# Cross-attention with rotary keys, then a gated sixteen-expert feed-forward layer

A Trainium2 kernel in raw Bass, and a series of changes to it. Each change is traced through the code, then its result is given.

The attention phase walks 32 pairs (four batches times eight head pairs) in eight steps each. While PE scores and attends pair n, it also projects K, Q and V of pair n + 1 and the output of pair n - 1, sharing the two PSUM banks `job_ps`. ACT evacuates, rounds and exponentiates, DVE and Pool form the low parts of operands that are split into an F32R high and low part, and SP moves data between DRAM and SBUF. The FFN phase then runs four chunks of 512 columns over sixteen experts with sigmoid gates, and its first chunk finishes the last attention pair. Within each phase, the order between engines comes from hand-counted semaphores.

## The inputs

The reference program's inputs, by name, type and shape:

~~~text
x: float32 [4, 512, 256]
ctx_1024: float32 [4, 1024, 256]
L0_xattn_cos: float32 [1024, 32]
L0_xattn_sin: float32 [1024, 32]
L0_xattn_ln_lat_g: float32 [256]
L0_xattn_ln_lat_b: float32 [256]
L0_xattn_ln_ctx_g: float32 [256]
L0_xattn_ln_ctx_b: float32 [256]
L0_xattn_Wq: float32 [256, 1024]
L0_xattn_Wkv: float32 [256, 2048]
L0_xattn_Wo: float32 [1024, 256]
L0_xattn_bo: float32 [256]
L0_ffn_expert_sel: float32 [16, 256]
L0_ffn_keys: float32 [16, 256, 128]
L0_ffn_values: float32 [16, 128, 256]
~~~

## The kernel

This version passes the check below. Parts that the changes do not touch are left out, as marked.

~~~python
from contextlib import ExitStack
from types import SimpleNamespace
import concourse.bass as bass
from concourse import mybir
F32 = mybir.dt.float32
F32R = mybir.dt.float32r
ALU = mybir.AluOpType
ACT = mybir.ActivationFunctionType
P = 128
DMA = 16
B, NQ, D = 4, 512, 256
S = 1024
HEADS, DH = 16, 64
INNER = HEADS * DH
KT = D // P
PAIRS = HEADS // 2
NPAIR = B * PAIRS
STEPS = 8
ALL = B * NQ
EXPERTS, HID = 16, 128
CHUNKS = ALL // 512
PER = 512 // P
WC = 3 * KT * P + D
EPS = 1e-5
CLIP_HI = 59874.141715197816
CLIP_LO = 1.670170079024566e-05
FIRST_TILES = 9
LAG = 2
POOL_STEPS = (2, 4, 6)
DVE_STEPS = (0, 1, 3, 5, 7)
def wait(eng, sem, value):
    if isinstance(value, int) and value <= 0:
        return
    eng.wait_ge(sem, value)
def raw(t):
    return t[:].bitcast(F32)
def shared_state(nc, st):
    def sb(name, shape, dt=F32):
        return st.enter_context(nc.sbuf_tensor(name, shape, dt))
    def sem(name):
        return st.enter_context(nc.semaphore(name))
# ... lines 42 to 59 left out
    sh.job_ps = [st.enter_context(nc.psum_tensor(f"job_ps{i}", [P, 512], F32)) for i in range(2)]
    sh.o_evac = [sem("o_evac_a"), sem("o_evac_b")]
    sh.ident_ready = sem("ident_ready")
    sh.den_inv = sem("den_inv")
    sh.o_scaled = sem("o_scaled")
    sh.o_hi_done = sem("o_hi_done")
    sh.o_split = sem("o_split")
    sh.w_split = sem("w_split")
    sh.y_projected = sem("y_projected")
    sh.y_added = sem("y_added")
    sh.logits_ready = sem("logits_ready")
    sh.gate_exp = sem("gate_exp")
    sh.gate_plus = sem("gate_plus")
    sh.gate_ready = sem("gate_ready")
    sh.gate_stored = sem("gate_stored")
    sh.key_split = sem("key_split")
    return sh
def product(pe, out, terms, start=True, stop=True):
    for i, (lhsT, rhs) in enumerate(terms):
        mm = pe.matmul(out, lhsT, rhs, start=start and i == 0, stop=stop and i == len(terms) - 1)
    return mm
def project_y(pe, sh, n, w_hi, w_lo):
    wait(pe, sh.o_split, n + 1)
    wait(pe, sh.w_split, n + 3)
    for mt in range(2):
        at = 3 * KT * P + mt * P
        hi, lo = w_hi[:, at:at + P], w_lo[:, at:at + P]
        product(pe, sh.job_ps[mt][:], [(hi, sh.o_hi[:]), (hi, sh.o_lo[:]), (lo, sh.o_hi[:])]
                ).then_inc(sh.y_projected, 1)
def invert_den(dve, sh, n, half):
    for h in range(2):
        wait(dve, sh.o_evac[h], 2 * n + 2)
    part = sh.den[:, 256 * half:256 * half + 256]
    dve.reciprocal(part, part).then_inc(sh.den_inv, 1)
def split_o(dve, sh, n):
    wait(dve, sh.den_inv, 2 * n + 2)
    dve.tensor_tensor(sh.o_raw[:], sh.o_raw[:], sh.den[:], ALU.mult).then_inc(sh.o_scaled, 1)
    wait(dve, sh.o_scaled, n + 1)
    wait(dve, sh.y_projected, 2 * n)
    dve.tensor_copy(sh.o_hi[:], sh.o_raw[:]).then_inc(sh.o_hi_done, 1)
    wait(dve, sh.o_hi_done, n + 1)
    dve.tensor_tensor(sh.o_lo[:], sh.o_raw[:], sh.o_hi[:], ALU.subtract).then_inc(sh.o_split, 1)
def add_y(dve, sh, n):
    for mt in range(2):
        wait(dve, sh.y_projected, 2 * n + 1 + mt)
        wait(dve, sh.y_added, 2 * n - 1 + mt)
        acc = sh.yT[:, mt, bass.ds((n // PAIRS) * NQ, NQ)]
        dve.tensor_tensor(acc, sh.job_ps[mt][:], acc, ALU.add).then_inc(sh.y_added, 1)
def logits(pe, sh, rhs_hi, rhs_lo):
    terms = []
    for k in range(KT):
        terms += [(sh.sel_hi[:, k, :], rhs_hi(k)), (sh.sel_hi[:, k, :], rhs_lo(k)), (sh.sel_lo[:, k, :], rhs_hi(k))]
    product(pe, sh.job_ps[0][:], terms).then_inc(sh.logits_ready, 1)
def exp_gate(act, sh, c):
    wait(act, sh.logits_ready, c + 1)
    wait(act, sh.gate_stored, DMA * c)
    act.activation(sh.gate[:], sh.job_ps[0][0:EXPERTS, :], ACT.Exp, scale=-1.0).then_inc(sh.gate_exp, 1)
def invert_gate(dve, sh, c, half):
    if half == 0:
        wait(dve, sh.gate_exp, c + 1)
        dve.tensor_scalar(sh.gate[:], sh.gate[:], 1.0, None, ALU.add).then_inc(sh.gate_plus, 1)
        wait(dve, sh.gate_plus, c + 1)
    part = sh.gate[:, 256 * half:256 * half + 256]
    dve.reciprocal(part, part).then_inc(sh.gate_ready, 1)
def store_gates(sp, sh, sel_dram, c):
    wait(sp, sh.gate_ready, 2 * c + 2)
    dst = sel_dram[bass.ds(c, 1), :, :].rearrange("a e n -> (a e) n")
    sp.dma_start(dst, sh.gate[:]).then_inc(sh.gate_stored, DMA)
def attention_phase(nc, sh, x, ctx_in, cosT, sinT, cols, Wq, Wkv, Wo, selT, keys, sel_dram):
    with ExitStack() as st:
        def sb(name, shape, dt=F32):
            return st.enter_context(nc.sbuf_tensor(name, shape, dt))
        def psum(name, shape):
            return st.enter_context(nc.psum_tensor(name, shape, F32))
        def sem(name):
            return st.enter_context(nc.semaphore(name))
# ... lines 136 to 239 left out
        def v_part(v, tiles):
            return v[:, tiles.start * 3 * DH:tiles.stop * 3 * DH].rearrange("p (t a d) -> p t a d", a=3, d=DH)[:, :, 0:3:2, :]
# ... lines 242 to 248 left out
        def w_part(w, which, k):
            at = (which * KT + k) * P
            return w[:, at:at + P]
        x_nh = [ctx_n, ctx_raw[0], ctx_raw[1], ctx_t32]
        x_nh = [t[:].rearrange("p k n -> p (k n)") if t is ctx_t32 else t[:] for t in x_nh]
        key_raw = [k_swap, vT32, cos_sb, sin_sb]
        def lot_part(t, lot):
            return t[:, lot // 2, lot % 2, :]
        block = st.enter_context(nc.Block())
        @block.sync
        def _(sp):
            def load_tile(t):
                slot = t % 2 if isinstance(t, int) else t_slot[0]
                tt = t % (B * STEPS)
                sp.dma_start(ctx_raw[slot][:], ctx_in[bass.ds(tt * P, P), :]).then_inc(tile_loaded[slot], DMA)
                sp.dma_start(x_raw[slot][:], x[bass.ds(tt * 64, 64), :]).then_inc(tile_loaded[slot], DMA)
# ... lines 265 to 282 left out
            def stack_q(p, h):
                wait(sp, scores_ready, STEPS * (p - 1) + 4 * (h + 1))
                src = slice(DH * h, DH * h + DH)
                for half in range(2):
                    dst = slice(DH * half, DH * half + DH)
                    sp.dma_start(raw(q_hh[h])[dst, :], raw(q_hi)[src, :]).then_inc(q_stacked[h], DMA)
                    sp.dma_start(raw(q_ll[h])[dst, :], raw(q_lo)[src, :]).then_inc(q_stacked[h], DMA)
            load_tile(0)
            load_weights(0)
# ... lines 292 to 305 left out
            stack_q(0, 1)
            def iteration(n, par, project, prep):
                if project:
                    swap_k(n + 1)
                    wait(sp, q_split, n + 2)
                if prep:
                    t_slot[0] = par
                    load_tile(n + FIRST_TILES + 1)
                if project:
                    stack_q(n + 1, 0)
                    load_weights(n + 3)
                    stack_q(n + 1, 1)
# ... lines 318 to 325 left out
            iteration(NPAIR - 2, 0, True, False)
            sp.wait_ge(k_roped, NPAIR)
            sp.wait_ge(v_turned, 2 * NPAIR)
            for lot in range(4):
                k, e = lot // 2, 8 * (lot % 2)
# ... lines 331 to 334 left out
        def _(pool):
# ... lines 336 to 339 left out
            def rstd(t, slot):
                wait(pool, stats_ready, 2 * t + 2)
                wait(pool, normed, 2 * (t - 1))
                pool.tensor_tensor(rstd_sb[slot][:], var_sb[slot][:], power[:], ALU.pow).then_inc(rstd_ready, 1)
            def split_tile(t):
# ... lines 345 to 355 left out
                pool.wait_ge(tile_hi, 2 * t + 2)
                pool.tensor_tensor(c_lo, c32, c_hi, ALU.subtract).then_inc(tile_split, 1)
                pool.tensor_tensor(x_lo, x32, x_hi, ALU.subtract).then_inc(tile_split, 1)
            def round_weights(w, par):
                wait(pool, w_loaded, 4 * DMA * (w + 1))
                wait(pool, v_projected, 2 * (w - 1))
                wait(pool, y_projected, 2 * (w - 3))
                pool.tensor_tensor(carry_pool[:], power[:], power[:], ALU.add)
                pool.tensor_copy(w_hi[par][:], w_raw[:]).then_inc(w_hi_done, 1)
            def split_weights(w, par):
                pool.wait_ge(w_hi_done, w + 1)
                pool.tensor_tensor(w_lo[par][:], w_raw[:], w_hi[par][:], ALU.subtract).then_inc(w_split, 1)
            for slot in range(2):
                pool.memset(var_sb[slot][:], 1.0).then_inc(power_ready, 1)
# ... lines 370 to 378 left out
            def split_probs(n, s):
                wait(pool, p_hi_done, STEPS * n + s + 1)
                pool.tensor_tensor(p_lo[s % 2][:], probs[s % 2][:], p_hi[s % 2][:],
                                   ALU.subtract).then_inc(p_split_pool, 1)
            def iteration(n, par, project, prep):
                if prep:
                    rstd(n + FIRST_TILES, 1 - par)
                split_probs(n, 2)
                round_weights(n + 2, par)
                split_probs(n, 4)
                split_weights(n + 2, par)
                if prep:
                    split_tile(n + FIRST_TILES)
                split_probs(n, 6)
            iteration(0, 0, True, True)
            iteration(1, 1, True, True)
            with pool.Fori(1, NPAIR // 2 - 1) as m:
                iteration(2 * m, 0, True, True)
                iteration(2 * m + 1, 1, True, True)
            iteration(NPAIR - 2, 0, True, False)
            def head_norm(t):
                pool.wait_ge(head_stats, t + 2)
                pool.tensor_tensor(rstd_h[:, t:t + 2], var_h[:, t:t + 2], power[:], ALU.pow).then_inc(head_rstd, 1)
                pool.wait_ge(head_rstd, t // 2 + 1)
                pool.wait_ge(tile_loaded[1], 2 * DMA * (NPAIR + STEPS) // 2)
                for i in (t, t + 1):
                    pool.tensor_scalar(x_nh[i], x2_head[:, i, :], mv_h[:, i, 0:1], rstd_h[:, i:i + 1],
                                       ALU.subtract, ALU.mult).then_inc(head_normed, 1)
            def split_keys(lot):
                pool.wait_ge(key_hi_done, lot + 1)
                pool.tensor_tensor(lot_part(ctxT_lo, lot), key_raw[lot][:], lot_part(ctxT_hi, lot),
                                   ALU.subtract).then_inc(sh.key_split, 1)
            n = NPAIR - 1
            head_norm(0)
            split_probs(n, 2)
            head_norm(2)
            round_weights(n + 2, 1)
            split_probs(n, 4)
            split_weights(n + 2, 1)
            split_keys(0)
            split_probs(n, 6)
            for lot in range(1, 4):
                split_keys(lot)
        @block.tensor
        def _(pe):
            def split_terms(par, which, rhs_hi, rhs_lo):
                terms = []
                for k in range(KT):
                    hi, lo = w_part(w_hi[par], which, k), w_part(w_lo[par], which, k)
                    terms += [(hi, rhs_hi(k)), (hi, rhs_lo(k)), (lo, rhs_hi(k))]
                return terms
            def ctx_cols(t, p, half):
                return lambda k: t[:, bass.ds((p // PAIRS) % 2, 1), k, bass.ds(half * 512, 512)]
            def x_cols(t, p):
                return lambda k: t[:, bass.ds((p // PAIRS) % 2, 1), k, :]
            def turn_tile(t):
                wait(pe, normed, 2 * t + 2)
# ... lines 436 to 441 left out
            def project_k(p, par, half):
                wait(pe, tile_split, 2 * (p + STEPS))
                wait(pe, w_split, p + 1)
                wait(pe, y_added, 2 * (p - 2) - 1 + half)
                wait(pe, v_split, 2 * p - 1 + half)
                product(pe, job_ps[half][:], split_terms(par, 1, ctx_cols(ctxT_hi, p, half), ctx_cols(ctxT_lo, p, half))
                        ).then_inc(k_projected, 1)
            def project_q(p, par):
                wait(pe, k_evac, 2 * p + 1)
                product(pe, job_ps[0][:], split_terms(par, 0, x_cols(xT_hi, p), x_cols(xT_lo, p))
                        ).then_inc(q_projected, 1)
# ... lines 453 to 478 left out
            def attend(n, s, par):
                g = STEPS * n + s
                h = s // 4
                if s == 0:
                    wait(pe, v_split, 2 * n + 2)
                    wait(pe, ones_ready, 4)
                if s % 4 == 0:
                    wait(pe, o_evac[h], 2 * n)
                wait_split(pe, n, s)
                for j in range(2):
                    tile = 2 * (s % 4) + j
                    at = tile * 3 * DH + DH * h
                    hi, lo = v_hi[par][:, at:at + P], v_lo[par][:, at:at + P]
                    terms = [(hi, p_hi[s % 2][:, j, :]), (hi, p_lo[s % 2][:, j, :]), (lo, p_hi[s % 2][:, j, :])]
                    mm = product(pe, o_ps[h][:], terms, start=(tile == 0), stop=(tile == S // P - 1))
                mm.then_inc(pv_done, 1)
# ... lines 495 to 498 left out
            project_k(0, 0, 0)
            wait(pe, affine_done, 4 * FIRST_TILES)
            project_k(0, 0, 1)
            project_q(0, 0)
# ... lines 503 to 519 left out
            def iteration(n, par, project, prep, first=False, head=False):
                nxt = 1 - par
                for s in range(STEPS):
                    scores(n, s, par)
                    if project:
                        if s < 2:
                            project_k(n + 1, nxt, s)
                        if s == 2:
                            project_q(n + 1, nxt)
                        if s == 3:
                            if prep:
                                wait(pe, k_evac, 2 * n + 4)
                                turn_tile(n + FIRST_TILES)
                            project_v(n + 1, nxt, 0)
                        if s == 4:
                            if head:
                                pe.wait_ge(head_added, 1)
                            if prep:
                                wait(pe, affine_done, 4 * (n + FIRST_TILES) + 4)
                            project_v(n + 1, nxt, 1)
                        if s in (5, 6):
                            turn_v(n + 1, s - 5)
                    if head:
                        if project and s == 3:
                            pe.wait_ge(k_evac, 2 * n + 4)
                            head_turn_y(0)
                        if not project and s == 0:
                            pe.wait_ge(y_added, 2 * (n - 1))
                            head_turn_y(2)
                        if not project and s == 1:
                            head_turn_x(0)
                        if not project and s == 3:
                            pe.wait_ge(head_added, 2)
                            head_turn_x(2)
                        if not project and s == 5:
                            pe.wait_ge(head_split, 2)
                            pe.wait_ge(sel_split, 1)
                            logits(pe, sh, lambda k: xT_hi[:, 0, k, :], lambda k: xT_lo[:, 0, k, :])
                    if s == 7 and not first:
                        if project:
                            wait(pe, v_split, 2 * (n + 2))
                        elif head:
                            pe.wait_ge(sh.gate_exp, 1)
                            pe.wait_ge(head_split, 2)
                        project_y(pe, sh, n - 1, w_hi[nxt], w_lo[nxt])
                    if s >= LAG:
                        attend(n, s - LAG, par)
                    elif not first:
                        attend(n - 1, s - LAG + STEPS, nxt)
            iteration(0, 0, True, True, first=True)
            iteration(1, 1, True, True)
            with pe.Fori(1, NPAIR // 2 - 1) as m:
                iteration(2 * m, 0, True, True)
                iteration(2 * m + 1, 1, True, True)
            iteration(NPAIR - 2, 0, True, False, head=True)
            iteration(NPAIR - 1, 1, False, False, head=True)
            for s in range(STEPS - LAG, STEPS):
                attend(NPAIR - 1, s, 1)
        @block.scalar
        def _(act):
            def affine(t):
                wait(act, turned, t + 1)
                wait(act, tile_split, 2 * t)
                for k in range(KT):
                    act.activation(ctx_t32[:, k, :], job_ps[1][:, k * P:(k + 1) * P], ACT.Identity,
                                   bias=b_ctx[:, k:k + 1], scale=g_ctx[:, k:k + 1]).then_inc(affine_done, 1)
# ... lines 586 to 588 left out
            def evac_k(p, half):
                wait(act, k_projected, 2 * p + 1 + half)
                wait(act, k_split, 2 * p)
                act.copy(k32[:, half * 512:(half + 1) * 512], job_ps[half][:]).then_inc(k_evac, 1)
            def round_q(p):
                wait(act, q_projected, p + 1)
                for h in range(2):
                    wait(act, q_stacked[h], 4 * DMA * p)
                act.copy(q_hi[:], job_ps[0][:]).then_inc(q_hi_done, 1)
            def evac_v(p, half):
                wait(act, v_projected, 2 * p + 1 + half)
                wait(act, v_turned, 2 * p)
                act.copy(vT32[:, half * 512:(half + 1) * 512], job_ps[half][:]).then_inc(v_evac, 1)
            def round_v(p, par, half):
                wait(act, v_turned, 2 * p + 1 + half)
# ... lines 604 to 606 left out
            def round_k(p, par, h):
                wait(act, k_roped, p + 1)
                wait(act, scores_ready, STEPS * (p - 1))
                rows = slice(DH * h, DH * h + DH)
                act.copy(k_stack[par][h][rows, :], k32[rows, :]).then_inc(k_hi_done, 1)
            def exp(n, s):
                g = STEPS * n + s
                wait(act, scores_ready, g + 1)
                wait_split(act, n, s - 2)
                act.activation(probs[s % 2][:], score_ps[s % 2][:], ACT.Exp, scale=DH ** -0.5).then_inc(exp_done, 1)
            def round_probs(n, s):
                g = STEPS * n + s
                wait(act, clipped, g + 1)
                wait(act, pv_done, g - 1)
                act.copy(p_hi[s % 2][:], probs[s % 2][:]).then_inc(p_hi_done, 1)
            def evac_o(n, h):
                wait(act, pv_done, STEPS * n + 4 * h + 4)
                wait(act, o_split, n)
                dst = slice(DH * h, DH * h + DH)
                other = slice(DH * (1 - h), DH * (1 - h) + DH)
                act.copy(o_raw[dst, :], o_ps[h][dst, :]).then_inc(o_evac[h], 1)
                act.copy(den[dst, :], o_ps[h][other, :]).then_inc(o_evac[h], 1)
            def round_weights(w, par):
                act.wait_ge(w_loaded, 4 * DMA * (w + 1))
                act.copy(w_hi[par][:], w_raw[:]).then_inc(w_hi_done, 1)
            round_weights(0, 0)
            act.wait_ge(consts_loaded, 9 * DMA)
            for t in range(FIRST_TILES):
                affine(t)
                if t == 1:
                    round_weights(1, 1)
            evac_k(0, 0)
            evac_k(0, 1)
            round_q(0)
            evac_v(0, 0)
            evac_v(0, 1)
            round_v(0, 0, 0)
            round_v(0, 0, 1)
            round_k(0, 0, 0)
            round_k(0, 0, 1)
            def head_round(t):
                act.wait_ge(tile_split, 2 * (NPAIR - 2 + FIRST_TILES))
                act.wait_ge(head_x_turned, t // 2 + 1)
                act.copy(xT_hi[:, 0, :, t * P:(t + 2) * P],
                         job_ps[t // 2][:].rearrange("p (k n) -> p k n", k=KT)).then_inc(head_hi, 1)
            def round_keys(lot):
                act.wait_ge(tile_split, 2 * (NPAIR - 2 + FIRST_TILES))
                act.wait_ge(keys_loaded, 4 * DMA)
                act.copy(lot_part(ctxT_hi, lot), key_raw[lot][:]).then_inc(key_hi_done, 1)
            def iteration(n, par, project, prep, first=False, head=False):
                for s in range(STEPS):
                    exp(n, s)
                    if project:
                        if s < 2:
                            evac_k(n + 1, s)
                        if s == 2:
                            round_q(n + 1)
                        if s == 3:
                            if prep:
                                affine(n + FIRST_TILES)
                            evac_v(n + 1, 0)
                        if s == 4:
                            evac_v(n + 1, 1)
                        if s in (5, 6):
                            round_v(n + 1, 1 - par, s - 5)
                            round_k(n + 1, 1 - par, s - 5)
                    if s == 2 and not first:
                        evac_o(n - 1, 1)
                    if head:
                        if s in (1, 3):
                            head_round(s - 1)
                        if s == 5:
                            exp_gate(act, sh, 0)
                        if s >= 4:
                            round_keys(s - 4)
                    if s == 7:
                        evac_o(n, 0)
                    round_probs(n, s)
# ... lines 685 to 693 left out
        def _(dve):
            def stats(t, slot):
# ... lines 696 to 703 left out
                dve.wait_ge(aggregated, 2 * t + 2)
                dve.tensor_scalar(var_sb[slot][:, 0:1], mv_c[slot][:, 1:2], EPS, None, ALU.add).then_inc(stats_ready, 1)
                dve.tensor_scalar(var_sb[slot][0:64, 1:2], mv_x[slot][:, 1:2], 1.0 + EPS, EPS * EPS,
                                  ALU.mult, ALU.add).then_inc(stats_ready, 1)
# ... lines 708 to 714 left out
            def split_tile(t):
                dve.wait_ge(affine_done, 4 * t + 4)
                bp, cs = t // STEPS, t % STEPS
                c_at, x_at = slice(cs * P, cs * P + P), slice(cs * 64, cs * 64 + 64)
                dve.tensor_copy(ctxT_hi[:, bp, :, c_at], ctx_t32[:]).then_inc(tile_hi, 1)
                dve.tensor_copy(xT_hi[:, bp, :, x_at], x_t32[:]).then_inc(tile_hi, 1)
                dve.wait_ge(tile_hi, 2 * t + 2)
                dve.tensor_tensor(ctxT_lo[:, bp, :, c_at], ctx_t32[:], ctxT_hi[:, bp, :, c_at],
                                  ALU.subtract).then_inc(tile_split, 1)
                dve.tensor_tensor(xT_lo[:, bp, :, x_at], x_t32[:], xT_hi[:, bp, :, x_at],
                                  ALU.subtract).then_inc(tile_split, 1)
            def split_weights(w, par):
                dve.wait_ge(w_hi_done, w + 1)
                dve.tensor_tensor(w_lo[par][:], w_raw[:], w_hi[par][:], ALU.subtract).then_inc(w_split, 1)
            def split_q(p):
                wait(dve, q_hi_done, p + 1)
# ... lines 731 to 738 left out
            def rope_add(p):
                wait(dve, k_times, 2 * p + 2)
                dve.tensor_tensor(k32[:], k32[:], k_swap[:], ALU.add).then_inc(k_roped, 1)
# ... lines 742 to 748 left out
            def split_v(p, par, half):
                wait(dve, v_hi_done, 2 * p + 1 + half)
                tiles = slice(4 * half, 4 * half + 4)
                dve.tensor_tensor(v_part(v_lo[par], tiles), job_ps[half][:].rearrange("p (t a d) -> p t a d", t=4, a=2),
                                  v_part(v_hi[par], tiles), ALU.subtract).then_inc(v_split, 1)
            def split_probs(n, s):
                wait(dve, p_hi_done, STEPS * n + s + 1)
                dve.tensor_tensor(p_lo[s % 2][:], probs[s % 2][:], p_hi[s % 2][:],
                                  ALU.subtract).then_inc(p_split_dve, 1)
# ... lines 758 to 775 left out
            for q in (0, 2):
                rows = slice(32 * q, 32 * q + 32)
                dve.tensor_scalar(sin_sb[rows, :], sin_sb[rows, :], -1.0, None, ALU.mult).then_inc(sin_signed, 1)
            dve.wait_ge(sin_signed, 2)
            split_q(0)
# ... lines 781 to 786 left out
            for mt in range(2):
                dve.tensor_scalar(yT[:, mt, :], yT[:, mt, :], bo[:, mt:mt + 1], None, ALU.add).then_inc(y_biased, 1)
            dve.wait_ge(y_biased, 2)
            dve.memset(raw(sh.sel_hi), 0.0).then_inc(sel_zero, 1)
            dve.memset(raw(sh.sel_lo), 0.0).then_inc(sel_zero, 1)
            def split_sel():
                dve.wait_ge(sel_zero, 2)
# ... lines 794 to 798 left out
            def head_rows(t):
# ... lines 800 to 810 left out
                for i in (t, t + 1):
                    dve.wait_ge(head_aggregated, i + 1)
                    dve.tensor_scalar(var_h[:, i:i + 1], mv_h[:, i, 1:2], EPS, None, ALU.add).then_inc(head_stats, 1)
            def head_split_x(t):
                dve.wait_ge(head_hi, t // 2 + 1)
                at = slice(t * P, (t + 2) * P)
                dve.tensor_tensor(xT_lo[:, 0, :, at], job_ps[t // 2][:].rearrange("p (k n) -> p k n", k=KT),
                                  xT_hi[:, 0, :, at], ALU.subtract).then_inc(head_split, 1)
            def iteration(n, par, project, prep, first=False, head=False):
                for s in range(STEPS):
                    clip(n, s)
                    if head:
                        if project and s == 1:
                            split_sel()
                        if project and s == 3:
                            head_rows(0)
                        if not project and s == 0:
                            head_rows(2)
                        if not project and s in (2, 4):
                            head_split_x(s - 2)
                    if s == 0 and prep:
                        stats(n + FIRST_TILES, 1 - par)
                    if s == 1 and prep:
                        normalize(n + FIRST_TILES, 1 - par)
                    if s == 2 and project:
                        split_q(n + 1)
                    if s in (2, 3) and not first:
                        invert_den(dve, sh, n - 1, s - 2)
                    if s == 4 and project:
                        rope_times(n + 1)
                    if s == 4 and project:
                        rope_add(n + 1)
                    if s == 5 and not first:
                        split_o(dve, sh, n - 1)
                    if s in (5, 6) and project:
                        split_v(n + 1, 1 - par, s - 5)
                    if s == 6 and project:
                        split_k(n + 1, 1 - par)
                    if s == 7 and not first:
                        add_y(dve, sh, n - 1)
                    if s in DVE_STEPS:
                        split_probs(n, s)
# ... lines 853 to 861 left out
def ffn_phase(nc, sh, x, values, sel_dram, out):
    with ExitStack() as st:
        def sb(name, shape, dt=F32):
            return st.enter_context(nc.sbuf_tensor(name, shape, dt))
        def psum(name, shape):
            return st.enter_context(nc.psum_tensor(name, shape, F32))
        def sem(name):
            return st.enter_context(nc.semaphore(name))
        TILES = ALL // P
        ARING = 4
        FLAG = 3
        GROUP = 4
        EVAC_AT, LOGITS_AT, TURN_OUT_AT, LAST_Y_AT = FLAG, 9, 12, 12
# ... lines 875 to 924 left out
        def added_before(c):
            return 0 if isinstance(c, int) and c == 0 else 6 * c - 2
        def lot_part(t, lot):
            return t[:, 4 * lot:4 * lot + 4, :]
        block = st.enter_context(nc.Block())
        @block.sync
        def _(sp):
            def copy_y(c):
                wait(sp, y_turned, PER * (c - 1))
                sp.dma_start(y_tile[:], yT[:, :, bass.ds(c * 512, 512)]).then_inc(y_copied, DMA)
            def load_gates(c, q, slot):
                wait(sp, gated, GROUP * (EXPERTS // GROUP * c + q - 1))
                src = sel_dram[bass.ds(c, 1), GROUP * q:GROUP * q + GROUP, :].rearrange("a e n -> a (e n)")
                sp.dma_start(sel_all[slot][:], src[0, :].partition_broadcast(P)).then_inc(sel_loaded[slot], DMA)
# ... lines 939 to 946 left out
            for lot in range(4):
                sp.dma_start(lot_part(val_raw, lot),
                             values[4 * lot:4 * lot + 4, :, :].rearrange("e h d -> h e d")
                             ).then_inc(val_loaded[lot], DMA)
                if lot == 0:
                    sp.dma_start(x2[:, PER:2 * PER, :],
# ... lines 953 to 956 left out
            for q in range(2, CHUNKS):
                sp.dma_start(x2[:, PER * q:PER * (q + 1), :],
                             x[512 * q:512 * (q + 1), :].rearrange("(t p) d -> p t d", p=P)).then_inc(x_moved, DMA)
            def chunk(c, first=False, last=False, copy=True):
                load_gates(c, 2, 0)
                load_gates(c, 3, 1)
                if not last:
                    if copy:
                        copy_y(c + 2)
                    store_gates(sp, sh, sel_dram, c + 1)
                    wait(sp, gate_stored, DMA * (c + 2))
                    load_gates(c + 1, 0, 0)
                if not first:
                    store(c - 1, added_before(c) + 1 + (0 if last else PER))
                if not last:
                    load_gates(c + 1, 1, 1)
            chunk(0, first=True)
            sp.wait_ge(sh.y_added, 2 * NPAIR)
            with sp.Fori(1, CHUNKS - 2) as c:
                chunk(c)
            chunk(CHUNKS - 2, copy=False)
            chunk(CHUNKS - 1, last=True)
            store(CHUNKS - 1, added_before(CHUNKS - 1) + 3)
            sp.wait_ge(x_moved, DMA * (3 + 2 * CHUNKS))
        @block.gpsimd
        def _(pool):
            pool.memset(power[:], -0.5).then_inc(power_ready, 1)
            pool.wait_ge(power_ready, 1)
            def invert_std(t, slot):
                wait(pool, stats_ready, t + 1)
                wait(pool, normed, t - 1)
                pool.tensor_tensor(rstd[slot][:], var_eps[slot][:], power[:], ALU.pow).then_inc(rstd_ready, 1)
            def split_values(lot):
                pool.wait_ge(val_hi_done, lot + 1)
                pool.tensor_tensor(lot_part(val_lo, lot), lot_part(val_raw, lot), lot_part(val_hi, lot),
                                   ALU.subtract).then_inc(val_split, 1)
            def split_act(g, e):
                wait(pool, act_hi_done, g + 1)
                pool.tensor_tensor(act_lo[e % ARING][:], act32[e % ARING][:], act_hi[e % ARING][:],
                                   ALU.subtract).then_inc(act_split, 1)
            def chunk(c, first=False, last=False):
                for e in range(EXPERTS):
                    split_act(EXPERTS * c + e, e)
                    if not last and e % 2 == 0 and e < 2 * PER:
                        invert_std(PER * c + e // 2, e // 2 % 2)
                    if first and e in (0, 1, 3, 5):
                        split_values((e + 1) // 2)
            chunk(0, first=True)
            with pool.Fori(1, CHUNKS - 1) as c:
                chunk(c)
            chunk(CHUNKS - 1, last=True)
        @block.tensor
        def _(pe):
            def turn_y(src, at):
                for mt in range(2):
                    tr = pe.transpose(turn_ps[0][:, mt * P:(mt + 1) * P], src[:, mt, at:at + P], ident[:])
                tr.then_inc(y_turned, 1)
            def turn_x(t, slot):
# ... lines 1015 to 1019 left out
            def chunk_cols(t, c):
                return lambda k: t[:, bass.ds(c % 2, 1), k, :]
            def chunk_logits(c):
                wait(pe, x_split, PER * c)
                logits(pe, sh, chunk_cols(xT_hi, c), chunk_cols(xT_lo, c))
# ... lines 1025 to 1034 left out
            def expert_out(c, g, e):
                wait(pe, act_split, g + 1)
                for mt in range(2):
                    if e == 0:
                        wait(pe, out_evac, 2 * (c - 1) + 1 + mt)
                    hi, lo = val_hi[:, e, mt * P:(mt + 1) * P], val_lo[:, e, mt * P:(mt + 1) * P]
                    mm = product(pe, out_ps[mt][:], [(hi, act_hi[e % ARING][:]), (hi, act_lo[e % ARING][:]),
                                                     (lo, act_hi[e % ARING][:])],
                                 start=(e == 0), stop=(e == EXPERTS - 1))
                mm.then_inc(summed, 1)
# ... lines 1045 to 1053 left out
            def chunk(c, first=False, last=False):
                for e in range(EXPERTS):
                    g = EXPERTS * c + e
                    expert_in(c, g, e)
                    if not last:
                        if e % 2 == 0 and e:
                            if e <= 2 * PER:
                                turn_x(PER * c + e // 2 - 1, (e // 2 - 1) % 2)
                        if e % 2 == 0 and e < 2 * PER:
                            if e == 0:
                                wait(pe, y_copied, DMA * (c + 1))
                                wait(pe, gate_exp, c + 1)
                            wait(pe, added, added_before(c) + e // 2)
                            turn_y(y_tile, e // 2 * P)
                        if e == LOGITS_AT:
                            wait(pe, added, added_before(c) + PER)
                            chunk_logits(c + 1)
                    if e == TURN_OUT_AT and not first:
                        if last:
                            wait(pe, added, added_before(c))
                        else:
                            wait(pe, gate_exp, c + 2)
                            wait(pe, x_split, PER * (c + 1))
                        turn_out(c - 1)
                    if first and e == LAST_Y_AT:
                        pe.wait_ge(gate_exp, 2)
                        pe.wait_ge(x_split, PER)
                        project_y(pe, sh, NPAIR - 1, sh.w_hi1, sh.w_lo1)
                    if first and e >= FLAG and (e - FLAG) % 4 == 0:
                        pe.wait_ge(val_split, (e - FLAG) // 4 + 1)
                    if e >= FLAG:
                        expert_out(c, g - FLAG, e - FLAG)
                    elif not first:
                        expert_out(c - 1, g - FLAG, e - FLAG + EXPERTS)
            chunk(0, first=True)
            pe.wait_ge(sh.y_added, 2 * NPAIR)
            with pe.Fori(1, CHUNKS - 1) as c:
                chunk(c)
            chunk(CHUNKS - 1, last=True)
            for e in range(EXPERTS - FLAG, EXPERTS):
                expert_out(CHUNKS - 1, EXPERTS * (CHUNKS - 1) + e, e)
            pe.wait_ge(added, added_before(CHUNKS - 1) + 2)
            turn_out(CHUNKS - 1)
        @block.scalar
        def _(act):
            def round_x(t, c, j):
                wait(act, x_turned, t + 1)
                act.copy(xT_hi[:, bass.ds(c % 2, 1), :, j * P:(j + 1) * P],
                         turn_ps[1][:, 0:KT * P].rearrange("p (a k n) -> p a k n", a=1, k=KT)).then_inc(x_hi_done, 1)
            def round_values(lot):
                act.wait_ge(val_loaded[lot], DMA)
                act.copy(lot_part(val_hi, lot), lot_part(val_raw, lot)).then_inc(val_hi_done, 1)
            def round_act(g, e):
                wait(act, gated, g + 1)
                wait(act, summed, g - ARING + 1)
                act.copy(act_hi[e % ARING][:], act32[e % ARING][:]).then_inc(act_hi_done, 1)
            def evac_out(c):
                wait(act, summed, EXPERTS * (c + 1))
                for mt in range(2):
                    act.copy(outT[:, mt, :], out_ps[mt][:]).then_inc(out_evac, 1)
            def chunk(c, first=False, last=False):
                for e in range(EXPERTS):
                    if e == EVAC_AT and not first:
                        evac_out(c - 1)
                    if first and e < 4:
                        round_values(e)
                    round_act(EXPERTS * c + e, e)
                    if not last:
                        if e % 2 == 0 and 0 < e <= 2 * PER:
                            round_x(PER * c + e // 2 - 1, c + 1, e // 2 - 1)
                        if e == LOGITS_AT:
                            exp_gate(act, sh, c + 1)
# ... lines 1126 to 1131 left out
        def _(dve):
            def residual(t, slot):
                wait(dve, y_turned, t + 1)
                row = x2[:, bass.ds(t + PER, 1), :].rearrange("p a d -> p (a d)")
                dve.tensor_tensor(row, turn_ps[0][:, 0:D], row, ALU.add).then_inc(added, 1)
            def stats(t, slot, count):
# ... lines 1138 to 1145 left out
                wait(dve, aggregated, t + 1)
                dve.tensor_scalar(var_eps[slot][:], mv[slot][:, 1:2], EPS, None, ALU.add).then_inc(stats_ready, 1)
            def normalize(t, slot):
                wait(dve, rstd_ready, t + 1)
# ... lines 1150 to 1177 left out
            def chunk(c, first=False, last=False):
                for e in range(EXPERTS):
                    gate_h(c, e)
                    t, j = PER * c + e // 2, e // 2
                    if e == 0 and not last:
                        if first:
                            dve.wait_ge(x1_loaded, DMA)
                        else:
                            dve.wait_ge(x_moved, 3 * DMA)
                    if not last:
                        if e % 2 == 0 and e < 2 * PER:
                            residual(t, j % 2)
                            stats(t, j % 2, added_before(c) + j + 1)
                        if e % 2 == 1 and e < 2 * PER:
                            normalize(t, j % 2)
                        if e % 2 == 0 and 0 < e <= 2 * PER:
                            split_x(t - 1, c + 1, j - 1)
                        if e in (LOGITS_AT + 1, LOGITS_AT + 2):
                            invert_gate(dve, sh, c + 1, e - LOGITS_AT - 1)
                    if first and e in (1, 3):
                        invert_den(dve, sh, NPAIR - 1, e // 2)
                    if first and e == 5:
                        split_o(dve, sh, NPAIR - 1)
                    if first and e == LAST_Y_AT:
                        add_y(dve, sh, NPAIR - 1)
                    if e in (TURN_OUT_AT, TURN_OUT_AT + 1) and not first:
                        add_out(c - 1, e - TURN_OUT_AT)
# ... lines 1205 to 1210 left out
def build(nc, x, ctx_in, cosT, sinT, cols, Wq, Wkv, Wo, selT, keys, values, out, sel_dram):
    with ExitStack() as st:
        sh = shared_state(nc, st)
        attention_phase(nc, sh, x, ctx_in, cosT, sinT, cols, Wq, Wkv, Wo, selT, keys, sel_dram)
        ffn_phase(nc, sh, x, values, sel_dram, out)
def kernel(x, ctx_1024, L0_xattn_cos, L0_xattn_sin, L0_xattn_ln_lat_g, L0_xattn_ln_lat_b, L0_xattn_ln_ctx_g,
# ... lines 1217 to 1238 left out
    ins = [nc.dram_tensor(name, a.shape, mybir.dt.from_np(a.dtype), kind="ExternalInput").ap()
           for name, a in arrays.items()]
    out = nc.dram_tensor("out", (ALL, D), F32, kind="ExternalOutput").ap()
    sel_dram = nc.dram_tensor("sel_dram", (CHUNKS, EXPERTS, 512), F32, kind="Internal").ap()
# ... lines 1243 to 1246 left out
~~~

## The check

Each version is built for the chip and then run in the instruction-level simulator with its race detector on. The run must end, and the outputs must be finite and agree with the reference within bounds. A version can fail by a data race (a PSUM bank conflict among them), a semaphore race, a deadlock, NaN or inf, wrong values, a read of memory that it has not written, or a refusal by the build. The simulator fills memory that was never written with NaN and refuses most reads of bytes that still belong to an earlier tile.

## Change 1, to the kernel above

~~~diff
--- before.py
+++ after.py
@@ -78,10 +78,12 @@
     for i, (lhsT, rhs) in enumerate(terms):
         mm = pe.matmul(out, lhsT, rhs, start=start and i == 0, stop=stop and i == len(terms) - 1)
     return mm
-def project_y(pe, sh, n, w_hi, w_lo):
+def project_y(pe, sh, n, w_hi, w_lo, wait_bank=None):
     wait(pe, sh.o_split, n + 1)
     wait(pe, sh.w_split, n + 3)
     for mt in range(2):
+        if wait_bank:
+            wait_bank(mt)
         at = 3 * KT * P + mt * P
         hi, lo = w_hi[:, at:at + P], w_lo[:, at:at + P]
         product(pe, sh.job_ps[mt][:], [(hi, sh.o_hi[:]), (hi, sh.o_lo[:]), (lo, sh.o_hi[:])]
@@ -556,12 +558,10 @@
                             pe.wait_ge(sel_split, 1)
                             logits(pe, sh, lambda k: xT_hi[:, 0, k, :], lambda k: xT_lo[:, 0, k, :])
                     if s == 7 and not first:
-                        if project:
-                            wait(pe, v_split, 2 * (n + 2))
-                        elif head:
+                        if not project:
                             pe.wait_ge(sh.gate_exp, 1)
-                            pe.wait_ge(head_split, 2)
-                        project_y(pe, sh, n - 1, w_hi[nxt], w_lo[nxt])
+                        project_y(pe, sh, n - 1, w_hi[nxt], w_lo[nxt],
+                                  (lambda mt: wait(pe, v_split, 2 * n + 3 + mt)) if project else None)
                     if s >= LAG:
                         attend(n, s - LAG, par)
                     elif not first:
~~~

The change gives project_y an optional per-bank wait, uses it at s == 7 to wait v_split once per half of job_ps, and drops the head_split wait before the attention phase's last projection. Two things are to be checked: whether each v_split count is reached only after split_v has read job_ps[mt], and whether an earlier wait in the last iteration orders head_split_x's reads of job_ps before project_y.

split_v(p, par, half) reads `job_ps[half][:]` and adds 1 to v_split, twice per pair. Pair p = n + 1 therefore brings the count to 2n + 3 with half 0 and to 2n + 4 with half 1. The lambda waits for `2 * n + 3 + mt` directly ahead of the product into `sh.job_ps[mt]`: 2n + 3 for bank 0, 2n + 4 for bank 1. split_v itself starts behind `wait(dve, v_hi_done, 2 * p + 1 + half)`, so ACT's rounding of that half is over too. On DVE it stands at s == 5 and s == 6, ahead of add_y at s == 7, so no circle arises.

Only `iteration(NPAIR - 1, 1, False, False, head=True)` takes the other branch. There head_split_x reads job_ps[0] with t = 0 and job_ps[1] with t = 2, one increment each. At s == 5 PE passes `pe.wait_ge(head_split, 2)` before logits, and matmuls start in program order, so project_y at s == 7 follows both reads. logits then rewrites job_ps[0], and `pe.wait_ge(sh.gate_exp, 1)` still covers exp_gate's read.

Verdict: it passes the check.

Result: the version passed the check.

## Change 2, to the kernel above

~~~diff
--- before.py
+++ after.py
@@ -78,10 +78,12 @@
     for i, (lhsT, rhs) in enumerate(terms):
         mm = pe.matmul(out, lhsT, rhs, start=start and i == 0, stop=stop and i == len(terms) - 1)
     return mm
-def project_y(pe, sh, n, w_hi, w_lo):
+def project_y(pe, sh, n, w_hi, w_lo, wait_bank=None):
     wait(pe, sh.o_split, n + 1)
     wait(pe, sh.w_split, n + 3)
     for mt in range(2):
+        if wait_bank:
+            wait_bank(mt)
         at = 3 * KT * P + mt * P
         hi, lo = w_hi[:, at:at + P], w_lo[:, at:at + P]
         product(pe, sh.job_ps[mt][:], [(hi, sh.o_hi[:]), (hi, sh.o_lo[:]), (lo, sh.o_hi[:])]
@@ -650,9 +652,8 @@
                 act.copy(xT_hi[:, 0, :, t * P:(t + 2) * P],
                          job_ps[t // 2][:].rearrange("p (k n) -> p k n", k=KT)).then_inc(head_hi, 1)
             def round_keys(lot):
-                act.wait_ge(tile_split, 2 * (NPAIR - 2 + FIRST_TILES))
                 act.wait_ge(keys_loaded, 4 * DMA)
-                act.copy(lot_part(ctxT_hi, lot), key_raw[lot][:]).then_inc(key_hi_done, 1)
+                act.copy(lot_part(ctxT_hi, lot), lot_part(raw(ctxT_lo), lot)).then_inc(key_hi_done, 1)
             def iteration(n, par, project, prep, first=False, head=False):
                 for s in range(STEPS):
                     exp(n, s)
~~~

The change adds an unused wait_bank parameter to project_y, makes round_keys read ctxT_lo instead of key_raw, and removes its tile_split wait. Two things are to be checked: whether round_keys' writes to ctxT_hi stay ordered after split_tile's last accesses to ctxT_hi, and whether ctxT_lo holds the raw keys of each lot when round_keys reads it.

head_round runs at s == 1 and s == 3 of ACT's head iteration, round_keys at s >= 4. head_round contains `act.wait_ge(tile_split, 2 * (NPAIR - 2 + FIRST_TILES))`, which is 78. Each split_tile adds 2; tiles 0 to 8 and Pool's tiles 9 to 38 (prep holds for n = 0 to 29) give 39 * 2 = 78. ACT's queue is strict FIFO, so round_keys still follows split_tile's last accesses to ctxT_hi and ctxT_lo.

ctxT_lo holds the context's rounding residues r, not keys, so ctxT_hi receives r rounded. split_keys, behind `pool.wait_ge(key_hi_done, lot + 1)`, then writes `key_raw[lot][:]` minus ctxT_hi into ctxT_lo. That count also puts it after ACT's read of the lot and after keys_loaded 64. High plus low is still the key, up to the F32R rounding of low: the residue cancels.

The kernel's split products, as split_terms lists them, add hi·x_hi, hi·x_lo and lo·x_hi. With nearly the whole key in lo, they miss lo·x_lo, where x_lo is what F32R rounding takes off x, and the bits that F32R rounding takes off lo itself. The cost is a rounding of the operands; no key is lost.

Verdict: it passes the check.

Result: the version passed the check.

## Change 3, on top of change 1

~~~diff
--- before.py
+++ after.py
@@ -988,7 +988,7 @@
                 pool.tensor_tensor(rstd[slot][:], var_eps[slot][:], power[:], ALU.pow).then_inc(rstd_ready, 1)
             def split_values(lot):
                 pool.wait_ge(val_hi_done, lot + 1)
-                pool.tensor_tensor(lot_part(val_lo, lot), lot_part(val_raw, lot), lot_part(val_hi, lot),
+                pool.tensor_tensor(lot_part(val_lo, lot), lot_part(raw(val_lo), lot), lot_part(val_hi, lot),
                                    ALU.subtract).then_inc(val_split, 1)
             def split_act(g, e):
                 wait(pool, act_hi_done, g + 1)
~~~

The change makes split_values take its minuend from val_lo, the buffer it also writes, instead of from val_raw. Two things are to be checked: whether val_lo holds the raw values of each lot when split_values reads it, and whether the wait on val_hi_done orders that read after every write that it depends on.

SP loads each lot of values into `lot_part(val_raw, lot)`, and round_values copies val_raw into val_hi. split_values is the instruction that fills val_lo. `raw(val_lo)` is `t[:].bitcast(F32)`: the same bytes viewed as F32, not a copy of val_raw. Pool's first call is split_values(0), at e == 0 of `chunk(0, first=True)`, and there it reads the very lot that it is about to write. val_lo is a tile of ffn_phase, which build enters after attention_phase has closed its ExitStack, so the bytes come from memory that attention's tiles used.

`pool.wait_ge(val_hi_done, lot + 1)` counts round_values' copies. At 1, lot 0 of val_raw has landed and lot 0 of val_hi is written; the count stands for no write to val_lo.

The simulator refuses most reads of bytes that still belong to an earlier tile, a `tensor_tensor` input's among them, so the run stops at split_values' read of val_lo. A chip would be harmed too: it would subtract val_hi from leftover data, and expert_out's `lo` term would carry the result into every output.

Verdict: it reads memory that it has not written, or goes out of bounds.

Result: the version read memory that it had not written, or went out of bounds.

~~~text
RuntimeError: Attempt to read data for sbuf tensor val_lo (id: 81) accessed memory that's potentially conflicting with
  - k_stack11 (line 133, 
~~~

## Change 4, on top of change 1

~~~diff
--- before.py
+++ after.py
@@ -408,7 +408,7 @@
                                        ALU.subtract, ALU.mult).then_inc(head_normed, 1)
             def split_keys(lot):
                 pool.wait_ge(key_hi_done, lot + 1)
-                pool.tensor_tensor(lot_part(ctxT_lo, lot), key_raw[lot][:], lot_part(ctxT_hi, lot),
+                pool.tensor_tensor(lot_part(ctxT_lo, lot), lot_part(raw(ctxT_lo), lot), lot_part(ctxT_hi, lot),
                                    ALU.subtract).then_inc(sh.key_split, 1)
             n = NPAIR - 1
             head_norm(0)
~~~

The change makes split_keys take its minuend from ctxT_lo, the buffer it also writes, instead of from key_raw[lot]. Two things are to be checked: whether the wait on key_hi_done orders split_keys' access to ctxT_lo after split_tile's writes and project_k's reads of it, and whether ctxT_lo holds the same raw keys that round_keys rounded into ctxT_hi.

round_keys waits for tile_split 78 before the copy that raises key_hi_done. Tiles 0 to 38 at two increments each make 78, so split_tile's writes to ctxT_lo are complete. project_k's last reads belong to pair 31, in PE's iteration(30); evac_k waits for k_projected 63 and 64, ahead of round_keys on ACT's FIFO queue. `pool.wait_ge(key_hi_done, lot + 1)` therefore puts split_keys behind both, and the order holds.

The contents are another matter. split_tile leaves ctx_t32 minus ctxT_hi in ctxT_lo, the context's rounding residue r. round_keys rounds `key_raw[lot][:]` into ctxT_hi; call that k. split_keys now writes r - k over r, where the low part of a key is key - k.

High plus low is then, up to rounding, k + r - k = r: the key cancels, in all four lots. In the form that split_terms lists, hi·x_hi + hi·x_lo + lo·x_hi leaves r·x_hi + k·x_lo, two terms of rounding size. The experts' hidden values lose their keys, and the outputs leave the reference.

Verdict: it gives wrong values.

Result: the version gave wrong values.

~~~text
output 0 (4, 512, 256): relative error 2.991e-01 (under 2e-2 is asked for); farthest at (3, 232, 71): 0.8131206631660461 for 2.7060258388519287
~~~
